# Final block of a graph-attention kernel: last tile normalised in den-scaled form, longer tile-by-tile tail, merged inverse/worst buffer and a lower fallback threshold

A Trainium2 kernel in raw Bass, reviewed for correctness before it was run.

## The reference

~~~python
import numpy as np
import jax
import jax.numpy as jnp
def _softmax(x, axis=-1):
    return jax.nn.softmax(x, axis=axis)
def _gelu(x):
    return jax.nn.gelu(x, approximate=True)
def _silu(x):
    return jax.nn.silu(x)
def _sigmoid(x):
    return jax.nn.sigmoid(x)
def _layernorm(x, axis=-1, eps=1e-05):
    m = jnp.mean(x, axis=axis, keepdims=True)
    v = jnp.var(x, axis=axis, keepdims=True)
    return (x - m) / jnp.sqrt(v + eps)
def _scatter_add(tgt, idx, src, axis=0):
    return tgt.at[idx].add(src)
def _segment_sum(src, seg, n):
    return jax.ops.segment_sum(src, seg, n)
kernel_name = 'mk_adj_resnorm_d1_adj_r2_415a81'
def setup_inputs(seed: int=0):
    np.random.seed(seed)
    _w = jnp.asarray
    def _rec_inputs():
        import jax
        import jax.numpy as jnp
        _gk = jax.random.key(seed)
        x = 0.0002279 + 0.9999 * jax.random.normal(jax.random.fold_in(_gk, 1), (4096, 128), jnp.float32)
        _a = jax.random.bernoulli(jax.random.fold_in(_gk, 2), 0.00195312, (4096, 4096))
        _a = jnp.logical_or(_a, jnp.swapaxes(_a, -1, -2))
        _a = jnp.logical_or(_a, jnp.eye(4096, dtype=bool))
        adj = _a.astype(jnp.int32)
        return (x, adj)
    x, adj = _rec_inputs()
    def _L0_gnn_setup():
        import jax, jax.numpy as jnp
        import numpy as np
        N, D = (4096, 128)
        key = jax.random.key(seed)
        k1, k2, k3 = jax.random.split(key, 3)
        adj = jax.random.randint(k1, (N, N), 0, 2, dtype=jnp.int32)
        emb = jax.random.normal(k2, (N, D), dtype=jnp.float32)
        attn = jax.random.normal(k3, (2 * D, 1), dtype=jnp.float32)
        return {'adj': adj, 'emb': emb, 'attn': attn}
    _L0_gnn_all = _L0_gnn_setup()
    _L0_gnn_in = {k: v for k, v in _L0_gnn_all.items() if k in ('attn',)}
    del _L0_gnn_all
    return {'x': x, 'adj': adj, 'L0_gnn_attn': _L0_gnn_in['attn']}
def reference(x, adj, L0_gnn_attn):
    import jax
    import jax.numpy as jnp
    def _L0_gnn_ref(adj, emb, attn):
        import jax, jax.numpy as jnp
        import numpy as np
        N, D = (4096, 128)
        d = emb.shape[1]
        s_i = emb @ attn[:d]
        s_j = emb @ attn[d:]
        e = jax.nn.leaky_relu(s_i + s_j.T, negative_slope=0.2)
        neg_inf = jnp.float32(-1000000000.0)
        e = e + jnp.where(adj > 0, jnp.float32(0.0), neg_inf)
        alpha = jax.nn.softmax(e, axis=1)
        return alpha @ emb
    x = _layernorm(x + _L0_gnn_ref(adj, x, L0_gnn_attn), axis=-1)
    return x
_drawn_inputs = setup_inputs
def setup_inputs(seed=0):
    import zlib
    import numpy as np
    out = dict(_drawn_inputs(seed))
    spreads = {}
    factors = {}
    for name, (base, spread) in spreads.items():
        noise = np.random.default_rng([zlib.crc32(name.encode()), seed]).standard_normal(out[name].shape)
        drawn = base * np.exp(spread * noise) if base else spread * noise
        out[name] = jnp.asarray(drawn.astype(out[name].dtype))
    for name, factor in factors.items():
        out[name] = (out[name] * factor).astype(out[name].dtype)
    return out
~~~

## The kernel before

This version passed the check below.

Parts that the change does not touch are left out, as marked.

~~~python
import concourse.bass as bass
from concourse import mybir
from contextlib import ExitStack
def gat_kernel(nc: bass.Bass, x: bass.AP, adj: bass.AP, attn: bass.AP, out: bass.AP):
    fp32 = mybir.dt.float32
    i32 = mybir.dt.int32
    u8 = mybir.dt.uint8
    u32 = mybir.dt.uint32
    ALU = mybir.AluOpType
    ACT = mybir.ActivationFunctionType
    X = mybir.AxisListType.X
    P = 128
    N, D = x.shape
    DEN = D - 1
    Q = 4
    B = 32
    K = 4
    F = N // (Q * B * K)
    QC = N // Q
    TILES = N // P
    CHUNKS = TILES
    T = 8
    STRIPES = 4
    SC = CHUNKS // STRIPES
    LOW_HALF = (0, 1)
    HIGH_HALF = (2, 3)
    BLOCKS = TILES // K
    PIECES = 4
    PC = CHUNKS // PIECES
    PF = F // PIECES
    ALL_PIECES = BLOCKS * PIECES
    ORDER = [(n, p) for p in range(PIECES) for n in range(2)] + [(n, p) for n in range(2, BLOCKS) for p in range(PIECES)]
    END = [max(g for g in range(ALL_PIECES) if ORDER[g][0] == n) + 1 for n in range(BLOCKS)]
    RUN = QC // PIECES
    ADJ_SLOTS = 5
    PROD_SLOT = 3
    XT_SLOT = 4
    BYTE_SLOTS = 3
    MASK_SLOTS = 6
    W_SLOTS = 12
    BY_DVE = 1
    SECOND_HALF_AT = 3
    HALVED = (0, 1, 2, 3, 4)
    TURN_AT = 5
    FIRST_TURN_AT = PC - 1
    TURN_BACK_AT = 6
    RESIDUAL_AT = 19
    TAKE_SUMS_AT = [8, 9, 13, 18, 22, 27, 31]
    SUM_ROWS_IN = 3
    Q_PIECES_AT = 6
    NORMALISE_IN = 4
    LAST = 8
    FINAL_GROUPS = [slice(0, 2), slice(2, 3), slice(3, 4)]
    EARLY = len(FINAL_GROUPS) - 2
    FINAL = TILES - K
    NORM_GROUPS = FINAL // K
    S_J_BY_ACT = 2
    SLOPE = 0.2
    EPS = 1e-5
    NEG_INF = -1e9
    LEAST = 1e-37
    MOST = 1e28
    BANK = 512
    RB = N // BANK
    XT_BANK = 4
    MAX_BANK = 4
    WARM_BANK = 2
    ATTN_J_BANK = 0
    ATTN_I_BANK = 1
    S_I_BANK = [3, 2, 1, 0, 5, 6, 7, 4]
    SUM_BANK = [3, 2]
    BACK_BANK = [1, 0]
    X_CUTS = [0, SC, 2 * SC, CHUNKS]
    X_PARTS = len(X_CUTS) - 1
    IN_FLIGHT = 3
    WARM = 14
    adj_v = adj.rearrange("(r f b k) (q u c) -> f u q b k r c", r=Q, f=F, b=B, k=K, q=Q, u=PIECES)
# ... lines 78 to 80 left out
    with ExitStack() as ctx:
        def sb(name, shape, dt):
            return ctx.enter_context(nc.sbuf_tensor(name, shape, dt))
        def sem(name):
            return ctx.enter_context(nc.semaphore(name))
# ... lines 86 to 91 left out
        sums = sb("sums", [P, K * P], fp32)
        neg_last = sb("neg_last", [P, CHUNKS], fp32)
        last_x = sb("last_x", [P, CHUNKS], fp32)
        q_row = sb("q_row", [P, N], fp32)
        unused = sb("unused", [P, K, D], fp32)
        attn_row_in = sb("attn_row_in", [1, 2 * D], fp32)
        attn_iw = sb("attn_iw", [P, P], fp32)
        attn_j = sb("attn_j", [P, D], fp32)
        ident = sb("ident", [P, P], fp32)
        ones = sb("ones", [P, P], fp32)
        s_j = sb("s_j", [P, CHUNKS], fp32)
        below_max = sb("below_max", [P, CHUNKS], fp32)
        r_j = sb("r_j", [P, CHUNKS], fp32)
        d_j = sb("d_j", [P, CHUNKS], fp32)
        smax = sb("smax", [P, 3], fp32)
        rden = sb("rden", [P, T], fp32)
        total = sb("total", [P, T], fp32)
        neg_mean = sb("neg_mean", [P, T], fp32)
        square_sum = sb("square_sum", [P, T], fp32)
        variance = sb("variance", [P, T], fp32)
        half = sb("half", [P, T], fp32)
        rstd = sb("rstd", [P, T], fp32)
        half_moments = sb("half_moments", [P, T, 6], fp32)
        moments = sb("moments", [P, T, 2], fp32)
        deviations = sb("deviations", [P, T], fp32)
        offset = sb("offset", [P, T], fp32)
        eps = sb("eps", [P, 1], fp32)
        worst = sb("worst", [P, T + 2], fp32)
        again = sb("again", [1, 1], i32)
        rows = adj_in[:, :, :, :, :].rearrange("p s k r c -> p s (k r c)")
        adj_rows = rows[:, 0, :]
        scores = rows[:, 1, :].bitcast(fp32)
        leaky = rows[:, 2, :].bitcast(fp32)
        turned = rows[:, 3, :].bitcast(fp32)
        spare = rows[:, 4, :].bitcast(fp32)
        prod = rows[:, PROD_SLOT, :].bitcast(fp32).rearrange("p (c d) -> p c d", d=D)
        xT = rows[:, XT_SLOT, :].bitcast(fp32)
        y = spare[:, 0:2 * D].rearrange("p (s d) -> p s d", d=D)
        attn_row = spare[:, 2 * D:3 * D]
        s_i = spare[:, 3 * D:3 * D + TILES]
        attn_col = spare[:, 4 * D:4 * D + 1]
        neg_max = spare[:, 4 * D + 2:4 * D + 4]
        den = spare[:, 4 * D + 4:4 * D + 6]
# ... lines 135 to 140 left out
        psum = ctx.enter_context(nc.psum_tensor("psum", [P, 8, BANK], fp32))
# ... lines 142 to 184 left out
        mean_ready = sem("mean_ready")
        squares_ready = sem("squares_ready")
        half_moments_ready = sem("half_moments_ready")
        moments_ready = sem("moments_ready")
        last_deviation_ready = sem("last_deviation_ready")
        last_rstd_ready = sem("last_rstd_ready")
        early_out_ready = sem("early_out_ready")
        last_out_ready = sem("last_out_ready")
        early_stored = sem("early_stored")
        last_stored = sem("last_stored")
        variance_ready = sem("variance_ready")
        rstd_ready = sem("rstd_ready")
        offset_ready = sem("offset_ready")
        out_ready = sem("out_ready")
        worst_ready = sem("worst_ready")
        worst_turned = sem("worst_turned")
        worst_found = sem("worst_found")
        again_ready = sem("again_ready")
        inputs_again = sem("inputs_again")
        wide_again = sem("wide_again")
        x_turned = sem("x_turned")
        x_turned_ready = sem("x_turned_ready")
        s_j_in_psum = sem("s_j_in_psum")
        s_j_row_ready = sem("s_j_row_ready")
        s_i_products = sem("s_i_products")
        adj_rows_free = sem("adj_rows_free")
        adj_rows_loaded = sem("adj_rows_loaded")
        score_step = sem("score_step")
        scores_ready = sem("scores_ready")
        probs_ready = sem("probs_ready")
        probs_turned = sem("probs_turned")
# ... lines 216 to 224 left out
        row_stored = sem("row_stored")
        def tile(t):
            return x_raw[:, t, :]
        def load_x(queue, quadrants, part):
# ... lines 229 to 232 left out
        def load_piece(queue, quadrants, g):
# ... lines 234 to 238 left out
            elif g == XT_SLOT:
                queue.wait_ge(s_i_in_psum, RB)
            elif ADJ_SLOTS <= g < ADJ_SLOTS + BY_DVE:
                queue.wait_ge(half_bytes_ready, 1)
# ... lines 243 to 260 left out
        def _(sp):
# ... lines 262 to 270 left out
            for g in range(EARLY, len(FINAL_GROUPS)):
                sp.wait_ge(last_out_ready, g - EARLY + 1)
                for q in LOW_HALF:
                    store_last(sp, g, q, last_stored)
            sp.wait_ge(again_ready, 1)
            with sp.If(sp.value_load(again[0:1, 0:1], min_val=0, max_val=1) > 0):
                sp.wait_ge(stored, 16 * Q * NORM_GROUPS)
                sp.wait_ge(early_stored, 16 * len(HIGH_HALF) * EARLY)
                sp.wait_ge(last_stored, 16 * (Q * len(FINAL_GROUPS) - len(HIGH_HALF) * EARLY))
                sp.dma_start(xi[:], xi_v).then_inc(inputs_again, 16)
                sp.dma_start(attn_col, attn[D:2 * D, :]).then_inc(inputs_again, 16)
                sp.dma_start(attn_row, attn[0:D, :].rearrange("d o -> o d").broadcast_to([P, D])).then_inc(inputs_again, 16)
                with sp.Fori(0, TILES) as t:
                    sp.wait_ge(adj_rows_free, t + 1)
                    sp.dma_start(adj_rows, adj[bass.ds(t * P, P), :]).then_inc(adj_rows_loaded, 16)
            sp.wait_ge(early_stored, 16 * len(HIGH_HALF) * EARLY)
            sp.wait_ge(last_stored, 16 * (Q * len(FINAL_GROUPS) - len(HIGH_HALF) * EARLY))
        @block.gpsimd
        def _(pool):
            nc.gpsimd.memset(ident[:], 0.0).then_inc(ident_zeroed, 1)
            pool.wait_ge(ident_zeroed, 1)
            nc.gpsimd.affine_select(out=ident[:], in_=ident[:], compare_op=ALU.not_equal, fill=1.0, base=0,
                                    pattern=[[-1, P]], channel_multiplier=1).then_inc(consts_ready, 1)
            nc.gpsimd.memset(half[:], -0.5)
            nc.gpsimd.memset(eps[:], EPS)
            nc.gpsimd.memset(rden[:], 0.0)
            nc.gpsimd.memset(worst[:], 0.0).then_inc(worst_ready, 1)
            pool.wait_ge(products_ready, STRIPES)
            nc.gpsimd.tensor_scalar(neg_last[:], x_raw[:, :, DEN], -1.0, 0.0, ALU.mult, ALU.add).then_inc(neg_last_ready, 1)
            pool.wait_ge(neg_last_ready, 1)
            pool.wait_ge(factors_ready, 1)
            nc.gpsimd.tensor_tensor(last_x[:], neg_last[:], d_j[:], ALU.mult).then_inc(last_x_ready, 1)
            for g in range(NORM_GROUPS):
                pool.wait_ge(total_ready, g + 1)
                nc.gpsimd.tensor_scalar(neg_mean[:, 0:K], total[:, 0:K], -1.0 / D, 0.0, ALU.mult, ALU.add).then_inc(mean_ready, 1)
                pool.wait_ge(squares_ready, g + 1)
                nc.gpsimd.tensor_scalar(variance[:, 0:K], square_sum[:, 0:K], 1.0 / D, EPS, ALU.mult, ALU.add).then_inc(variance_ready, 1)
                pool.wait_ge(variance_ready, g + 1)
                nc.gpsimd.tensor_tensor(rstd[:, 0:K], variance[:, 0:K], half[:, 0:K], ALU.pow).then_inc(rstd_ready, 1)
                pool.wait_ge(rstd_ready, g + 1)
                nc.gpsimd.tensor_tensor(offset[:, 0:K], neg_mean[:, 0:K], rstd[:, 0:K], ALU.mult).then_inc(offset_ready, 1)
                pool.wait_ge(out_ready, g + 1)
                for q in range(Q):
                    pool.dma_start(out_v[g, q, :, :],
                                   x_raw[B * q:B * (q + 1), g * K:(g + 1) * K, :].rearrange("b k d -> b (k d)")).then_inc(stored, 16)
            for g, v in enumerate(FINAL_GROUPS[:EARLY]):
                pool.wait_ge(moments_ready, v.stop)
                nc.gpsimd.tensor_scalar(variance[:, v], moments[:, v, 1], 1.0, EPS,
                                        ALU.mult, ALU.add)
                nc.gpsimd.tensor_scalar(neg_mean[:, v], moments[:, v, 0], -1.0, 0.0,
                                        ALU.mult, ALU.add).then_inc(variance_ready, 1)
                pool.wait_ge(variance_ready, NORM_GROUPS + g + 1)
                nc.gpsimd.tensor_tensor(rstd[:, v], variance[:, v], half[:, v], ALU.pow).then_inc(rstd_ready, 1)
                pool.wait_ge(rstd_ready, NORM_GROUPS + g + 1)
                nc.gpsimd.tensor_tensor(offset[:, v], neg_mean[:, v], rstd[:, v], ALU.mult).then_inc(offset_ready, 1)
            for g in range(EARLY):
                pool.wait_ge(early_out_ready, g + 1)
                for q in HIGH_HALF:
                    store_last(pool, g, q, early_stored)
        @block.scalar
        def _(act):
# ... lines 332 to 334 left out
            for m in range(RB):
                act.wait_ge(xT_in_psum, m + 1)
                nc.scalar.copy(xT[:, m * BANK:(m + 1) * BANK], banks[XT_BANK + m % 4][:, :]).then_inc(xT_ready, 1)
                if m == 0:
                    load_piece(act, HIGH_HALF[0:1], 1)
# ... lines 340 to 348 left out
            act.wait_ge(below_max_ready, 1)
            nc.scalar.activation(d_j[:], below_max[:], ACT.Exp, scale=SLOPE).then_inc(factors_ready, 1)
            nc.scalar.activation(r_j[:], below_max[:], ACT.Exp, scale=1 - SLOPE)
            nc.scalar.activation(xj[:, :, DEN], below_max[:], ACT.Exp, scale=SLOPE)
            def q_piece(rb):
                act.wait_ge(s_i_in_psum, rb + 1)
                nc.scalar.activation(q_row[:, rb * BANK:(rb + 1) * BANK], banks[S_I_BANK[rb]][:, :], ACT.Exp,
                                     bias=smax[:, 2:3], scale=SLOPE - 1).then_inc(q_ready, 1)
            def scale_xj(first, stop):
                for c in range(first, stop):
                    nc.scalar.activation(xj[:, c, 0:DEN], x_raw[:, c, 0:DEN], ACT.Identity, bias=last_x[:, c:c + 1],
                                         scale=d_j[:, c:c + 1]).then_inc(xj_scaled, 1)
            def bytes_may_go(g):
                act.wait_ge(adj_loaded[g % ADJ_SLOTS], 16 * Q * (g // ADJ_SLOTS + 1))
# ... lines 363 to 388 left out
            def normalise(g):
# ... lines 390 to 393 left out
                last.then_inc(out_ready, 1)
            act.wait_ge(worst_ready, 1)
            act.wait_ge(max_scaled, 1)
            q_piece(0)
# ... lines 398 to 432 left out
            sum_rows(NORM_GROUPS - 1)
            sum_squares(NORM_GROUPS - 1)
            normalise(NORM_GROUPS - 1)
            act.wait_ge(consts_ready, 1)
            nc.scalar.activation(deviations[:, 0:1], eps[:], ACT.Sqrt).then_inc(last_deviation_ready, 1)
            act.wait_ge(last_deviation_ready, 1)
            def last_normalise(g):
                v = FINAL_GROUPS[g]
                act.wait_ge(offset_ready, NORM_GROUPS + g + 1)
                for t in range(v.start, v.stop):
                    last = nc.scalar.activation(tile(FINAL + t), tile(FINAL + t), ACT.Identity,
                                                bias=offset[:, t:t + 1], scale=rstd[:, t:t + 1])
                last.then_inc(early_out_ready, 1)
            def last_deviations(g):
                v = FINAL_GROUPS[g]
                act.wait_ge(moments_ready, v.stop)
                nc.scalar.activation(deviations[:, v], moments[:, v, 1], ACT.Sqrt, bias=eps[:]).then_inc(last_deviation_ready, 1)
            for g in range(EARLY - 1):
                last_normalise(g)
            last_deviations(EARLY)
            last_normalise(EARLY - 1)
            last_deviations(EARLY + 1)
            for g in range(EARLY, len(FINAL_GROUPS)):
                act.wait_ge(last_out_ready, g - EARLY + 1)
                for q in HIGH_HALF:
                    store_last(act, g, q, last_stored)
            act.wait_ge(stored, 16 * Q * NORM_GROUPS)
            act.wait_ge(again_ready, 1)
            with act.If(act.value_load(again[0:1, 0:1], min_val=0, max_val=1) > 0):
                act.wait_ge(inputs_again, 48)
                with act.Fori(0, TILES // 4) as m:
                    nc.scalar.copy(x_staged.rearrange("p (c d) -> p c d", d=D), xi[:, bass.ds(m * 4, 4), :]).then_inc(staged, 1)
                    act.wait_ge(x_turned, m + 1)
                    nc.scalar.copy(turned[:, bass.ds(m * BANK, BANK)], banks[0][:, :]).then_inc(x_turned_ready, 1)
                with act.Fori(0, RB) as rb:
                    act.wait_ge(s_j_in_psum, rb + 1)
                    nc.scalar.copy(s_j_row[:, bass.ds(rb * BANK, BANK)], banks[0][:, :]).then_inc(s_j_row_ready, 1)
                with act.Fori(0, TILES) as t:
                    act.wait_ge(scores_ready, t + 1)
# ... lines 472 to 474 left out
                    with act.Fori(0, CHUNKS // 4) as m:
                        nc.scalar.copy(probs, scores[:, bass.ds(m * BANK, BANK)]).then_inc(staged, 1)
                        act.wait_ge(probs_turned, t * (CHUNKS // 4) + m + 1)
                        nc.scalar.copy(probs_t, banks[0][:, :]).then_inc(turned_ready, 1)
                    act.wait_ge(mean_again, t + 1)
                    nc.scalar.activation(unused[:, 0, :], y[:, 0, :], ACT.Square, bias=neg_mean[:, 0:1],
                                         accum_out=square_sum[:, 0:1]).then_inc(squares_again, 1)
                    act.wait_ge(squares_again, t + 1)
                    nc.scalar.activation(deviation[:, 0:1], square_sum[:, 0:1], ACT.Sqrt, bias=eps[:],
                                         scale=1.0 / D).then_inc(deviation_ready, 1)
                    act.wait_ge(scale_ready, t + 1)
                    nc.scalar.activation(y[:, 1, :], y[:, 0, :], ACT.Identity, bias=offset[:, 0:1],
                                         scale=deviation[:, 1:2]).then_inc(row_out_ready, 1)
                    act.wait_ge(row_out_ready, t + 1)
                    act.dma_start(out[bass.ds(t * P, P), :], y[:, 1, :]).then_inc(row_stored, 16)
                    act.wait_ge(row_stored, 16 * t + 16)
        @block.vector
        def _(dve):
# ... lines 493 to 496 left out
            def product_of(st):
                c = slice(st * SC, (st + 1) * SC)
                nc.vector.tensor_tensor(prod[:, c, :], x_raw[:, c, :], attn_j[:].unsqueeze(1).broadcast_to([P, SC, D]),
                                        ALU.mult).then_inc(products_ready, 1)
            nc.vector.memset(ones[:], 1.0).then_inc(ones_ready, 1)
            dve.wait_ge(attn_j_in_psum, 1)
            nc.vector.tensor_copy(attn_j[:], banks[ATTN_J_BANK][:, 0:D]).then_inc(attn_j_ready, 1)
            dve.wait_ge(attn_i_in_psum, 1)
            nc.vector.tensor_copy(attn_iw[:], banks[ATTN_I_BANK][:, 0:P]).then_inc(attn_wide, 1)
            dve.wait_ge(attn_j_ready, 1)
            dve.wait_ge(x_loaded[0], 16 * Q)
# ... lines 508 to 517 left out
            dve.wait_ge(s_j_by_act_ready, 1)
            nc.vector.reduce_max(smax[:, 0:1], s_j[:], X).then_inc(row_max_ready, 1)
            dve.wait_ge(max_spread, 1)
            nc.vector.reduce_max(smax[:, 1:2], banks[MAX_BANK][:, 0:P], X).then_inc(max_found, 1)
            dve.wait_ge(max_found, 1)
            nc.vector.tensor_scalar(below_max[:], s_j[:], smax[:, 1:2], None, ALU.subtract).then_inc(below_max_ready, 1)
            nc.vector.tensor_scalar(smax[:, 2:3], smax[:, 1:2], SLOPE - 1, None, ALU.mult).then_inc(max_scaled, 1)
            def turn(g):
                if g >= MASK_SLOTS:
# ... lines 527 to 534 left out
            def first_to_bytes(g):
                dve.wait_ge(adj_loaded[g], 16 * Q)
                nc.vector.tensor_scalar(mask_bytes[:, g, :, :, :], adj_in[:, g, :, :, :], 0.0, None,
                                        ALU.is_gt).then_inc(first_bytes_ready, 1)
            def turn_half(g, f):
                part = slice(f * P, (f + 1) * P)
                src = mask_bytes[:, g % BYTE_SLOTS, :, :, part].bitcast(u32).rearrange("p k r w -> p (k r) w")
                dst = mask_t[:, g % MASK_SLOTS, f, :, :].rearrange("p i k -> p (i k)").bitcast(u32)
                nc.vector.transpose(dst.rearrange("p (r a) -> p r a", a=B), src).then_inc(mask_ready if f else half_mask_ready, 1)
            def first_half():
                part = slice(0, P)
                nc.vector.tensor_scalar(mask_bytes[:, 0, :, :, part], adj_in[:, 0, :, :, part], 0.0, None,
                                        ALU.is_gt).then_inc(half_bytes_ready, 1)
                dve.wait_ge(half_bytes_ready, 1)
                turn_half(0, 0)
            dve.wait_ge(adj_loaded[0], 16 * Q)
            first_half()
            def group_of(n):
                return FINAL_GROUPS if n == BLOCKS - 1 else [slice(0, K)]
            def sums_of(n, t):
                if n == BLOCKS - 1:
                    return banks[(n * K + t) % 8][:, 0:P]
                return banks[BACK_BANK[n % 2]][:, t * P:(t + 1) * P]
            def denominators(n, g):
                v = group_of(n)[g]
                if n < BLOCKS - 1:
                    dve.wait_ge(turned_back, n + 1)
                    den = banks[BACK_BANK[n % 2]].rearrange("p (t d) -> p t d", d=P)[:, :, DEN]
                else:
                    if v.stop < K:
                        dve.wait_ge(tile_summed, v.stop)
                    else:
                        dve.wait_ge(weights_used, (n + 1) * CHUNKS)
                    bank = (n * K + v.start) % 8
                    den = psum[:, bank:bank + v.stop - v.start, DEN]
                nc.vector.tensor_scalar(rden[:, v], den, LEAST, None, ALU.max).then_inc(den_ready, 1)
            def invert(n, g):
                v = group_of(n)[g]
                dve.wait_ge(den_ready, n + g + 1)
                nc.vector.reciprocal(rden[:, v], rden[:, v]).then_inc(rden_ready, 1)
            def add_x(n, g):
                v = group_of(n)[g]
                dve.wait_ge(rden_ready, n + g + 1)
                for t in range(v.start, v.stop):
                    features = tile(n * K + t)[:, 0:DEN]
                    nc.vector.scalar_tensor_tensor(features, sums_of(n, t)[:, 0:DEN], rden[:, t:t + 1],
                                                   features, ALU.mult, ALU.add).then_inc(y_ready, 1)
            def largest_inverse(n):
                dve.wait_ge(rden_ready, n + len(group_of(n)))
                dve.wait_ge(worst_ready, n + 1)
                nc.vector.tensor_tensor(worst[:, 0:T], worst[:, 0:T], rden[:], ALU.max).then_inc(worst_ready, 1)
            def residual(n):
                dve.wait_ge(worst_ready, 1)
                for g in range(len(group_of(n))):
                    denominators(n, g)
                    invert(n, g)
                    add_x(n, g)
                largest_inverse(n)
            def mean_and_variance(g):
                tiles = range(FINAL_GROUPS[g].start, FINAL_GROUPS[g].stop)
                for t in tiles:
                    dve.wait_ge(y_ready, FINAL + t + 1)
                    nc.vector.bn_stats(half_moments[:, t, :], tile(FINAL + t)).then_inc(half_moments_ready, 1)
                for t in tiles:
                    dve.wait_ge(half_moments_ready, t + 1)
                    nc.vector.bn_aggr(moments[:, t, :], half_moments[:, t, :]).then_inc(moments_ready, 1)
            def last_normalise(g):
                v = FINAL_GROUPS[g]
                dve.wait_ge(last_deviation_ready, g - EARLY + 2)
                nc.vector.reciprocal(rstd[:, v], deviations[:, v]).then_inc(last_rstd_ready, 1)
                dve.wait_ge(last_rstd_ready, g - EARLY + 1)
                for t in range(v.start, v.stop):
                    last = nc.vector.tensor_scalar(tile(FINAL + t), tile(FINAL + t), moments[:, t, 0:1], rstd[:, t:t + 1],
                                                   ALU.subtract, ALU.mult)
                last.then_inc(last_out_ready, 1)
            def final_residual(n):
                for g in range(len(FINAL_GROUPS) + 1):
                    if g < len(FINAL_GROUPS):
                        denominators(n, g)
                        invert(n, g)
                        add_x(n, g)
                        mean_and_variance(g)
                    else:
                        largest_inverse(n)
                        dve.wait_ge(worst_ready, n + 2)
                        nc.vector.reduce_max(worst[:, T:T + 1], worst[:, 0:T], X).then_inc(worst_found, 1)
                    if g > EARLY:
                        last_normalise(g - 1)
            def weigh(g, j):
                n, p = ORDER[g]
                c = p * PC + j
                if g * PC + j >= W_SLOTS:
                    dve.wait_ge(weights_used, g * PC + j - W_SLOTS + 1)
                nc.vector.scalar_tensor_tensor(
                    weights[:, slot_of(g * PC + j), :], q_row[:, n * BANK:(n + 1) * BANK], r_j[:, c:c + 1],
                    mask_t[:, g % MASK_SLOTS, j // K, :, j % K],
                    ALU.max, ALU.min).then_inc(weights_ready, 1)
            for g, (n, p) in enumerate(ORDER):
                if p == 0:
                    dve.wait_ge(q_ready, n + 1)
                for j in range(PC):
                    if j == 0 and g in HALVED:
                        dve.wait_ge(half_mask_ready, HALVED.index(g) + 1)
# ... lines 638 to 645 left out
                            dve.wait_ge(first_bytes_ready, 1)
                            turn_half(0, 1)
                        else:
                            dve.wait_ge(bytes_ready, g - BY_DVE + 1)
                            turn_half(g, 1)
                    if j == (FIRST_TURN_AT if g == 0 else TURN_AT) and g + 1 < ALL_PIECES:
                        if g + 1 < BY_DVE:
                            first_to_bytes(g + 1)
                        if g + 1 in HALVED:
                            dve.wait_ge(act_half_ready, HALVED.index(g + 1))
                            turn_half(g + 1, 0)
                        else:
                            turn(g + 1)
            final_residual(BLOCKS - 1)
            dve.wait_ge(worst_turned, 1)
            nc.vector.reduce_max(worst[0:1, T + 1:T + 2], banks[0][0:1, 0:P], X).then_inc(worst_found, 1)
            dve.wait_ge(worst_found, 2)
            nc.vector.tensor_scalar(again[:], worst[0:1, T + 1:T + 2], MOST, None, ALU.is_gt).then_inc(again_ready, 1)
            dve.wait_ge(again_ready, 1)
            with dve.If(dve.value_load(again[0:1, 0:1], min_val=0, max_val=1) > 0):
                dve.wait_ge(inputs_again, 48)
                nc.vector.tensor_scalar(attn_iw[:], ones[:], attn_col, None, ALU.mult).then_inc(wide_again, 1)
                nc.vector.tensor_tensor(leaky.rearrange("p (t d) -> p t d", t=TILES), xi[:],
                                        attn_row.unsqueeze(1).broadcast_to([P, TILES, D]),
                                        ALU.mult).then_inc(s_i_products, 1)
                dve.wait_ge(s_i_products, 1)
                nc.vector.reduce_sum(s_i, leaky.rearrange("p (t d) -> p t d", t=TILES), X).then_inc(adj_rows_free, 1)
                dve.wait_ge(adj_rows_free, 1)
                dve.wait_ge(s_j_row_ready, RB)
                with dve.Fori(0, TILES) as t:
                    nc.vector.tensor_scalar(scores, s_j_row[:], s_i[:, bass.ds(t, 1)], None, ALU.add).then_inc(score_step, 1)
                    dve.wait_ge(score_step, t * 4 + 1)
                    nc.vector.scalar_tensor_tensor(leaky, scores, SLOPE, scores, ALU.mult, ALU.max).then_inc(score_step, 1)
                    dve.wait_ge(score_step, t * 4 + 2)
                    dve.wait_ge(adj_rows_loaded, 16 * t + 16)
                    nc.vector.tensor_scalar(scores, adj_rows, 0.0, NEG_INF, ALU.is_le, ALU.mult).then_inc(adj_rows_free, 1)
                    dve.wait_ge(adj_rows_free, t + 2)
                    nc.vector.tensor_tensor(scores, scores, leaky, ALU.add).then_inc(score_step, 1)
                    dve.wait_ge(score_step, t * 4 + 3)
                    nc.vector.reduce_max(neg_max[:, 0:1], scores, X).then_inc(score_step, 1)
                    dve.wait_ge(score_step, t * 4 + 4)
                    nc.vector.tensor_scalar(neg_max[:, 1:2], neg_max[:, 0:1], -1.0, None, ALU.mult).then_inc(scores_ready, 1)
                    dve.wait_ge(sum_ready, t + 1)
                    nc.vector.reciprocal(den[:, 1:2], den[:, 0:1]).then_inc(row_step, 1)
                    dve.wait_ge(row_step, t * 4 + 1)
                    nc.vector.scalar_tensor_tensor(y[:, 0, :], banks[4][:, 0:D], den[:, 1:2],
                                                   xi[:, bass.ds(t, 1), :].rearrange("p o d -> p (o d)"),
                                                   ALU.mult, ALU.add).then_inc(row_step, 1)
                    dve.wait_ge(row_step, t * 4 + 2)
                    nc.vector.reduce_sum(total[:, 0:1], y[:, 0, :], X).then_inc(row_step, 1)
                    dve.wait_ge(row_step, t * 4 + 3)
                    nc.vector.tensor_scalar(neg_mean[:, 0:1], total[:, 0:1], -1.0 / D, None, ALU.mult).then_inc(mean_again, 1)
                    dve.wait_ge(deviation_ready, t + 1)
                    nc.vector.reciprocal(deviation[:, 1:2], deviation[:, 0:1]).then_inc(row_step, 1)
                    dve.wait_ge(row_step, t * 4 + 4)
                    nc.vector.tensor_tensor(offset[:, 0:1], neg_mean[:, 0:1], deviation[:, 1:2],
                                            ALU.mult).then_inc(scale_ready, 1)
                    dve.wait_ge(row_stored, 16 * t + 16)
        @block.tensor
        def _(pe):
# ... lines 706 to 714 left out
            def turn_x(m):
# ... lines 716 to 719 left out
                for k in range(K):
                    last = nc.tensor.transpose(banks[XT_BANK + m % 4][:, k * P:(k + 1) * P], x_raw[:, m * K + k, :], ident[:])
                last.then_inc(xT_in_psum, 1)
            def s_i_piece(rb):
                pe.wait_ge(attn_wide, 1)
# ... lines 725 to 747 left out
            def turn_back(n):
# ... lines 749 to 751 left out
                else:
                    pe.wait_ge(y_ready, (n - 1) * K)
                for t in range(K):
                    last = nc.tensor.transpose(banks[BACK_BANK[n % 2]][:, t * P:(t + 1) * P], sums[:, t * P:(t + 1) * P], ident[:])
                last.then_inc(turned_back, 1)
            def block_product(g, j):
                n, p = ORDER[g]
                c = p * PC + j
                nc.tensor.matmul(banks[SUM_BANK[n % 2]][:, :], xj[:, c, :], weights[:, slot_of(g * PC + j), :],
                                 start=(c == 0), stop=(c == CHUNKS - 1)).then_inc(weights_used, 1)
            def product(c, t):
                slot = slot_of((BLOCKS - 1) * CHUNKS + c)
                return nc.tensor.matmul(banks[((BLOCKS - 1) * K + t) % 8][:, 0:D], weights[:, slot, t * P:(t + 1) * P],
                                        xj[:, c, :], start=(c == 0), stop=(c == CHUNKS - 1))
            for g, (n, p) in enumerate(ORDER):
                for j in range(PC):
# ... lines 768 to 772 left out
                    if p == 0 and j == 0:
# ... lines 774 to 777 left out
                        else:
                            pe.wait_ge(q_ready, RB)
                    if n < BLOCKS - 1:
                        block_product(g, j)
                    else:
                        for t in range(K):
                            last = product(p * PC + j, t)
                        last.then_inc(weights_used, 1)
                    for m in range(BLOCKS - 1):
                        if g == END[m] and j == TURN_BACK_AT:
                            turn_back(m)
            for t in range(K):
                for c in range(CHUNKS - LAST, CHUNKS):
                    if t == 0:
                        pe.wait_ge(weights_ready, (BLOCKS - 1) * CHUNKS + c + 1)
                    last = product(c, t)
                    if t == K - 1:
                        last.then_inc(weights_used, 1)
                if t < K - 1:
                    last.then_inc(tile_summed, 1)
            pe.wait_ge(worst_found, 1)
            nc.tensor.transpose(banks[0][0:1, 0:P], worst[:, T:T + 1], ident[:]).then_inc(worst_turned, 1)
            pe.wait_ge(again_ready, 1)
            with pe.If(pe.value_load(again[0:1, 0:1], min_val=0, max_val=1) > 0):
                def turn_staged(source, done):
                    for k in range(4):
                        last = nc.tensor.transpose(banks[0][:, k * P:(k + 1) * P], source[:, k * P:(k + 1) * P], ident[:])
                    last.then_inc(done, 1)
                with pe.Fori(0, TILES // 4) as m:
                    pe.wait_ge(staged, m + 1)
                    turn_staged(x_staged, x_turned)
                pe.wait_ge(x_turned_ready, TILES // 4)
                pe.wait_ge(wide_again, 1)
                def s_j_piece(rb):
                    nc.tensor.matmul(banks[0][:, :], attn_iw[:], turned[:, bass.ds(rb * BANK, BANK)],
                                     start=True, stop=True).then_inc(s_j_in_psum, 1)
                s_j_piece(0)
                with pe.Fori(1, RB) as rb:
                    pe.wait_ge(s_j_row_ready, rb)
                    s_j_piece(rb)
                pe.wait_ge(s_j_row_ready, RB)
                def products(m, start=False, stop=False):
                    for k in range(4):
# ... lines 821 to 824 left out
                M = CHUNKS // 4
# ... lines 826 to 839 left out
_INS = ['x', 'adj', 'L0_gnn_attn']
def kernel(**inputs):
# ... lines 842 to 847 left out
    for name in _INS:
        a = _np.ascontiguousarray(inputs[name])
        arrays[f"in_{name}_dram"] = a
        args.append(nc.dram_tensor(f"in_{name}_dram", a.shape, _mybir.dt.from_np(a.dtype), kind="ExternalInput").ap())
    args.append(nc.dram_tensor("out_0_dram", (4096, 128), _mybir.dt.float32, kind="ExternalOutput").ap())
# ... lines 853 to 856 left out
~~~

## The change

The change shortens the tail after the last matmul. For the last tile the residual is formed as den·x + sums, with no wait for a reciprocal. LayerNorm then cancels the factor den, provided epsilon is scaled by den², which the scalar engine computes from the denominator column. The last feature of that tile is lowered by one beforehand, so that a single full-width operation yields den·x there too. The reciprocal is kept only for the range check. It now sits beside the running maximum so that one reduction covers both, and LAST grows to 12 to overlap more of the earlier tiles' work.

~~~diff
--- before.py
+++ after.py
@@ -48,9 +48,9 @@
     TAKE_SUMS_AT = [8, 9, 13, 18, 22, 27, 31]
     SUM_ROWS_IN = 3
     Q_PIECES_AT = 6
     NORMALISE_IN = 4
-    LAST = 8
+    LAST = 12
     FINAL_GROUPS = [slice(0, 2), slice(2, 3), slice(3, 4)]
     EARLY = len(FINAL_GROUPS) - 2
     FINAL = TILES - K
     NORM_GROUPS = FINAL // K
@@ -58,9 +58,9 @@
     SLOPE = 0.2
     EPS = 1e-5
     NEG_INF = -1e9
     LEAST = 1e-37
-    MOST = 1e28
+    MOST = 1e12
     BANK = 512
     RB = N // BANK
     XT_BANK = 4
     MAX_BANK = 4
@@ -103,9 +103,11 @@
         below_max = sb("below_max", [P, CHUNKS], fp32)
         r_j = sb("r_j", [P, CHUNKS], fp32)
         d_j = sb("d_j", [P, CHUNKS], fp32)
         smax = sb("smax", [P, 3], fp32)
-        rden = sb("rden", [P, T], fp32)
+        worst = sb("worst", [P, 2 * T + 2], fp32)
+        rden = worst[:, T:2 * T]
+        eps_den = sb("eps_den", [P, 1], fp32)
         total = sb("total", [P, T], fp32)
         neg_mean = sb("neg_mean", [P, T], fp32)
         square_sum = sb("square_sum", [P, T], fp32)
         variance = sb("variance", [P, T], fp32)
@@ -115,9 +117,8 @@
         moments = sb("moments", [P, T, 2], fp32)
         deviations = sb("deviations", [P, T], fp32)
         offset = sb("offset", [P, T], fp32)
         eps = sb("eps", [P, 1], fp32)
-        worst = sb("worst", [P, T + 2], fp32)
         again = sb("again", [1, 1], i32)
         rows = adj_in[:, :, :, :, :].rearrange("p s k r c -> p s (k r c)")
         adj_rows = rows[:, 0, :]
         scores = rows[:, 1, :].bitcast(fp32)
@@ -196,8 +197,10 @@
         rstd_ready = sem("rstd_ready")
         offset_ready = sem("offset_ready")
         out_ready = sem("out_ready")
         worst_ready = sem("worst_ready")
+        lowered = sem("lowered")
+        eps_den_ready = sem("eps_den_ready")
         worst_turned = sem("worst_turned")
         worst_found = sem("worst_found")
         again_ready = sem("again_ready")
         inputs_again = sem("inputs_again")
@@ -292,13 +295,15 @@
             nc.gpsimd.affine_select(out=ident[:], in_=ident[:], compare_op=ALU.not_equal, fill=1.0, base=0,
                                     pattern=[[-1, P]], channel_multiplier=1).then_inc(consts_ready, 1)
             nc.gpsimd.memset(half[:], -0.5)
             nc.gpsimd.memset(eps[:], EPS)
-            nc.gpsimd.memset(rden[:], 0.0)
             nc.gpsimd.memset(worst[:], 0.0).then_inc(worst_ready, 1)
             pool.wait_ge(products_ready, STRIPES)
             nc.gpsimd.tensor_scalar(neg_last[:], x_raw[:, :, DEN], -1.0, 0.0, ALU.mult, ALU.add).then_inc(neg_last_ready, 1)
             pool.wait_ge(neg_last_ready, 1)
+            pool.wait_ge(xT_in_psum, RB)
+            nc.gpsimd.tensor_scalar(x_raw[:, CHUNKS - 1, DEN:D], x_raw[:, CHUNKS - 1, DEN:D], 1.0, -1.0,
+                                    ALU.mult, ALU.add).then_inc(lowered, 1)
             pool.wait_ge(factors_ready, 1)
             nc.gpsimd.tensor_tensor(last_x[:], neg_last[:], d_j[:], ALU.mult).then_inc(last_x_ready, 1)
             for g in range(NORM_GROUPS):
                 pool.wait_ge(total_ready, g + 1)
@@ -444,16 +449,20 @@
                                                 bias=offset[:, t:t + 1], scale=rstd[:, t:t + 1])
                 last.then_inc(early_out_ready, 1)
             def last_deviations(g):
                 v = FINAL_GROUPS[g]
+                if v.stop == K:
+                    act.wait_ge(weights_used, BLOCKS * CHUNKS)
+                    bank = (BLOCKS * K - 1) % 8
+                    nc.scalar.activation(eps_den[:], banks[bank][:, DEN:D], ACT.Square, scale=EPS ** 0.5).then_inc(eps_den_ready, 1)
+                    act.wait_ge(eps_den_ready, 1)
                 act.wait_ge(moments_ready, v.stop)
-                nc.scalar.activation(deviations[:, v], moments[:, v, 1], ACT.Sqrt, bias=eps[:]).then_inc(last_deviation_ready, 1)
-            for g in range(EARLY - 1):
+                nc.scalar.activation(deviations[:, v], moments[:, v, 1], ACT.Sqrt,
+                                     bias=eps_den[:] if v.stop == K else eps[:]).then_inc(last_deviation_ready, 1)
+            for g in range(EARLY):
                 last_normalise(g)
-            last_deviations(EARLY)
-            last_normalise(EARLY - 1)
-            last_deviations(EARLY + 1)
             for g in range(EARLY, len(FINAL_GROUPS)):
+                last_deviations(g)
                 act.wait_ge(last_out_ready, g - EARLY + 1)
                 for q in HIGH_HALF:
                     store_last(act, g, q, last_stored)
             act.wait_ge(stored, 16 * Q * NORM_GROUPS)
@@ -581,9 +590,9 @@
                                                    features, ALU.mult, ALU.add).then_inc(y_ready, 1)
             def largest_inverse(n):
                 dve.wait_ge(rden_ready, n + len(group_of(n)))
                 dve.wait_ge(worst_ready, n + 1)
-                nc.vector.tensor_tensor(worst[:, 0:T], worst[:, 0:T], rden[:], ALU.max).then_inc(worst_ready, 1)
+                nc.vector.tensor_tensor(worst[:, 0:T], worst[:, 0:T], rden, ALU.max).then_inc(worst_ready, 1)
             def residual(n):
                 dve.wait_ge(worst_ready, 1)
                 for g in range(len(group_of(n))):
                     denominators(n, g)
@@ -606,21 +615,31 @@
                 for t in range(v.start, v.stop):
                     last = nc.vector.tensor_scalar(tile(FINAL + t), tile(FINAL + t), moments[:, t, 0:1], rstd[:, t:t + 1],
                                                    ALU.subtract, ALU.mult)
                 last.then_inc(last_out_ready, 1)
+            def add_scaled_x(n):
+                t = K - 1
+                dve.wait_ge(lowered, 1)
+                dve.wait_ge(weights_used, (n + 1) * CHUNKS)
+                whole = sums_of(n, t)
+                nc.vector.scalar_tensor_tensor(tile(n * K + t), tile(n * K + t), whole[:, DEN:DEN + 1], whole,
+                                               ALU.mult, ALU.add).then_inc(y_ready, 1)
             def final_residual(n):
-                for g in range(len(FINAL_GROUPS) + 1):
-                    if g < len(FINAL_GROUPS):
-                        denominators(n, g)
-                        invert(n, g)
-                        add_x(n, g)
-                        mean_and_variance(g)
-                    else:
-                        largest_inverse(n)
-                        dve.wait_ge(worst_ready, n + 2)
-                        nc.vector.reduce_max(worst[:, T:T + 1], worst[:, 0:T], X).then_inc(worst_found, 1)
-                    if g > EARLY:
-                        last_normalise(g - 1)
+                for g in range(len(FINAL_GROUPS) - 1):
+                    denominators(n, g)
+                    invert(n, g)
+                    add_x(n, g)
+                    mean_and_variance(g)
+                    if g >= EARLY:
+                        last_normalise(g)
+                add_scaled_x(n)
+                mean_and_variance(len(FINAL_GROUPS) - 1)
+                denominators(n, len(FINAL_GROUPS) - 1)
+                invert(n, len(FINAL_GROUPS) - 1)
+                dve.wait_ge(rden_ready, n + len(FINAL_GROUPS))
+                dve.wait_ge(worst_ready, n + 1)
+                nc.vector.reduce_max(worst[:, 2 * T:2 * T + 1], worst[:, 0:2 * T], X).then_inc(worst_found, 1)
+                last_normalise(len(FINAL_GROUPS) - 1)
             def weigh(g, j):
                 n, p = ORDER[g]
                 c = p * PC + j
                 if g * PC + j >= W_SLOTS:
@@ -657,11 +676,11 @@
                         else:
                             turn(g + 1)
             final_residual(BLOCKS - 1)
             dve.wait_ge(worst_turned, 1)
-            nc.vector.reduce_max(worst[0:1, T + 1:T + 2], banks[0][0:1, 0:P], X).then_inc(worst_found, 1)
+            nc.vector.reduce_max(worst[0:1, 2 * T + 1:2 * T + 2], banks[0][0:1, 0:P], X).then_inc(worst_found, 1)
             dve.wait_ge(worst_found, 2)
-            nc.vector.tensor_scalar(again[:], worst[0:1, T + 1:T + 2], MOST, None, ALU.is_gt).then_inc(again_ready, 1)
+            nc.vector.tensor_scalar(again[:], worst[0:1, 2 * T + 1:2 * T + 2], MOST, None, ALU.is_gt).then_inc(again_ready, 1)
             dve.wait_ge(again_ready, 1)
             with dve.If(dve.value_load(again[0:1, 0:1], min_val=0, max_val=1) > 0):
                 dve.wait_ge(inputs_again, 48)
                 nc.vector.tensor_scalar(attn_iw[:], ones[:], attn_col, None, ALU.mult).then_inc(wide_again, 1)
@@ -795,9 +814,9 @@
                         last.then_inc(weights_used, 1)
                 if t < K - 1:
                     last.then_inc(tile_summed, 1)
             pe.wait_ge(worst_found, 1)
-            nc.tensor.transpose(banks[0][0:1, 0:P], worst[:, T:T + 1], ident[:]).then_inc(worst_turned, 1)
+            nc.tensor.transpose(banks[0][0:1, 0:P], worst[:, 2 * T:2 * T + 1], ident[:]).then_inc(worst_turned, 1)
             pe.wait_ge(again_ready, 1)
             with pe.If(pe.value_load(again[0:1, 0:1], min_val=0, max_val=1) > 0):
                 def turn_staged(source, done):
                     for k in range(4):
~~~

## The check

The check is the build for the chip, then a run in the instruction-level simulator with its race detector on. The run must end, and the outputs must be finite and agree with the reference within bounds. The ways it can end:

A. it passes
B. a data race: two accesses to the same memory (SBUF, PSUM or DRAM) that nothing orders, a PSUM bank conflict among them
C. a semaphore race: a wait that different increments can meet, or an increment or clear that is not ordered with a wait and can change what the wait sees
D. deadlock or hang: instructions wait on each other for ever, whether the build finds the cycle, the simulator stops, or the run times out
E. NaN or inf turns up in an output or on the way
F. wrong values: finite, but they differ from the reference by more than the check allows
G. a read of memory that was never written or still holds another tile's data, or an access out of bounds
H. the build refuses the kernel: no space, an operand or instruction that the hardware rules do not allow, or a check of the builder such as low-precision accumulation
I. the chip stops the program with an error

## The review, before the run

**Algebra.** For features below DEN, `add_scaled_x` gives den·x + sums. At column DEN it gives den·(x−1) + den = den·x. Variance scales by den², and `Square` with `scale=EPS ** 0.5` gives den²·EPS. Safe.

**Lowering x_raw[:, 31, 127].**
- DVE's products are covered by `products_ready, STRIPES`.
- Pool's own read is covered by `neg_last_ready`.
- The PE transposes are covered by `xT_in_psum, RB`.
- `scale_xj` reads only `0:DEN`, which is disjoint.
- DVE waits on `lowered`.
- ACT passes all eight `xT_in_psum` waits before `factors_ready`, so Pool's new wait closes no cycle.
- The fallback reloads `xi` from DRAM.

**LAST = 12 with W_SLOTS = 12.** The deferred weights are numbers 244..255. Weight 255 needs `weights_used` ≥ 244, and PE reaches 244 before the tail. They fit exactly, with no deadlock, if the omitted skip is keyed to LAST. `turn_back(6)` falls at g=28, j=6, before the deferred range. `weights_used` ends at 256 and `tile_summed` at 3.

**Counts.**
- `y_ready` is 28+2+1+1 = 32, against a wait of FINAL+4 = 32.
- `half_moments_ready` and `moments_ready` reach 4.
- `den_ready` and `rden_ready` reach 10.
- `worst_ready` is 1+7 = 8, equal to n+1.
- `last_deviation_ready` is 1, 2, 3 against waits of 2 and 3.
- `last_out_ready` reaches 2.
- ACT now runs `last_normalise(0)` first. That needs Pool's `offset_ready` 8, which needs only `moments_ready` 2, so there is no cycle.

**worst/rden.** The memset covers all 18 columns before `worst_ready`. The final maximum reads 0:16 after rden is complete. Columns 16 and 17 are used consistently by DVE and PE. Safe.

**Operands.** `scalar_tensor_tensor` has one PSUM tensor, one PSUM pointer scalar and one SBUF tensor. A pointer scalar does not count toward the one-PSUM-tensor limit.

**PSUM bank 7, the place that deserves the least trust.** The last tile's sums lie in bank (7·4+3)%8 = 7. Two engines now read that bank after the same event:
- DVE: `dve.wait_ge(weights_used, (n + 1) * CHUNKS)`, then `scalar_tensor_tensor(..., whole[:, DEN:DEN + 1], whole, ...)`. Later `denominators` reads column DEN of the same bank.
- ACT: `act.wait_ge(weights_used, BLOCKS * CHUNKS)`, then `activation(eps_den[:], banks[bank][:, DEN:D], ACT.Square, ...)`.

Both wait for 256 and both cover all four quadrants. Nothing orders one against the other. `moments_ready` 4 is waited on only after ACT's read, and DVE waits for `last_deviation_ready` 3 only in `last_normalise(2)`, after its own reads. `last_out_ready` 1 orders ACT's read after the previous tile but not against DVE's reads.

The Trainium skill's "PSUM — Partial Sum Buffer" states that two different engines on one bank and quadrant at once raise a collision, read against read included. In the visible earlier code DVE and ACT take their data from different banks or in an ordered sequence, so this exposure is new. An ordinary byte race needs a write and would let it through. A bank-conflict check that follows the hardware rule would not. A repair is to put ACT's read behind `y_ready` 32 and `denominators` behind `eps_den_ready`, or to take both denominators from one SBUF copy.

**Fallback threshold.** s_j has a deviation near 11.3 and a maximum near 40, with about 17 neighbours per row. Some rows have a best neighbour more than 27.6 below the maximum, so 1/den exceeds 1e12. `MOST = 1e12` therefore probably sends the real input through the slow path, which 1e28 did not. Its visible waits are consistent: stores finish before `inputs_again`, and `score_step` and `row_step` advance four per trip. It should cost time rather than correctness, but it is less exercised code. Without it, tile 31 would have den² near 1e-28, still normal fp32.

Chances: A 0.40, B 0.46, C 0.02, D 0.03, E 0.01, F 0.03, G 0.01, H 0.03, I 0.01.

Forecast: B

## The result

The version failed with a data race.

~~~text
PsumBankConflict: PSUM bank conflict (core 0): Activation READ(psum) and the earlier DVE READ(psum) both use PSUM bank 7, partitions 0-31, and nothing orders them: the earlier instruction is DVE instruction #376 and engine Activation is only synchronized with DVE instructions through #372. Two engines may not access one 2048-byte PSUM bank within the same 32-partition quadrant at the same time, reads included and whether or not their bytes overlap (here partitions 0-127 on DVE and 0-127 on Activation): the bank is one single-ported RAM per partition and the hardware does not arbitrate. On trn2 the NEFF runs to completion and NRT reports TRAINIUM_NC_ERROR_TYPE_PSUM_COLLISION (NRT_EXEC_COMPLETED_WITH_ERR, code 1004), a colliding read can return corrupted data and a colliding Activation or DVE write is mostly dropped; measured for every pairing of a PE write, an Activation read or write and a DVE read or write in one block, clean across quadrants and across banks. Order the two with a semaphore wait, or put them on different banks. (neuron-cc's scheduler fences such pairs, in a pass concourse does not run; Tile serializes the accesses to each PSUM bank.)
Prior Instruction I-1778 : DVE TensorScalarPtr wait:S[weights_used]>=256 out=[dt.float32@worst_set+11:[[18, 128], [1, 1]]] in=[dt.float32@psum_set+3711:[[4096, 128], [512, 1]], 0.0000000000000000000000000000000000001] op0=AluOpType.max reverse0=False op1=AluOpType.bypass reverse1=False apply_transpose=False is_tensor_scalar_addr=False is_scalar_tensor_tensor=False is_tensor_tensor_scan=False negate_second_output=False  update:S[den_ready]++1
Current Instruction I-852 : ACT Activation wait:S[weights_used]>=256 out=[dt.float32@eps_den_set:[[1, 128], [1, 1]]] in=[dt.float32@psum_set+3711:[[4096, 128], [1, 1]], 0, 0.0031622776601683794, 0] func=ActivationFunctionType.Square  update:S[eps_den_ready]++1
~~~

## The repair

A later version passed the same check. Against the failing version:

~~~diff
--- before.py
+++ after.py
@@ -445,19 +445,19 @@
                 v = FINAL_GROUPS[g]
                 act.wait_ge(offset_ready, NORM_GROUPS + g + 1)
                 for t in range(v.start, v.stop):
                     last = nc.scalar.activation(tile(FINAL + t), tile(FINAL + t), ACT.Identity,
                                                 bias=offset[:, t:t + 1], scale=rstd[:, t:t + 1])
                 last.then_inc(early_out_ready, 1)
             def last_deviations(g):
                 v = FINAL_GROUPS[g]
                 if v.stop == K:
-                    act.wait_ge(weights_used, BLOCKS * CHUNKS)
+                    act.wait_ge(y_ready, TILES)
                     bank = (BLOCKS * K - 1) % 8
                     nc.scalar.activation(eps_den[:], banks[bank][:, DEN:D], ACT.Square, scale=EPS ** 0.5).then_inc(eps_den_ready, 1)
                     act.wait_ge(eps_den_ready, 1)
                 act.wait_ge(moments_ready, v.stop)
                 nc.scalar.activation(deviations[:, v], moments[:, v, 1], ACT.Sqrt,
                                      bias=eps_den[:] if v.stop == K else eps[:]).then_inc(last_deviation_ready, 1)
             for g in range(EARLY):
                 last_normalise(g)
             for g in range(EARLY, len(FINAL_GROUPS)):
@@ -627,18 +627,19 @@
                 for g in range(len(FINAL_GROUPS) - 1):
                     denominators(n, g)
                     invert(n, g)
                     add_x(n, g)
                     mean_and_variance(g)
                     if g >= EARLY:
                         last_normalise(g)
                 add_scaled_x(n)
                 mean_and_variance(len(FINAL_GROUPS) - 1)
+                dve.wait_ge(eps_den_ready, 1)
                 denominators(n, len(FINAL_GROUPS) - 1)
                 invert(n, len(FINAL_GROUPS) - 1)
                 dve.wait_ge(rden_ready, n + len(FINAL_GROUPS))
                 dve.wait_ge(worst_ready, n + 1)
                 nc.vector.reduce_max(worst[:, 2 * T:2 * T + 1], worst[:, 0:2 * T], X).then_inc(worst_found, 1)
                 last_normalise(len(FINAL_GROUPS) - 1)
             def weigh(g, j):
                 n, p = ORDER[g]
                 c = p * PC + j
~~~

## Which parts matter

Each of these was run through the same check:

- only the part of the repair at lines 454 to 454 (from `act.wait_ge(weights_used, BLOCKS * CHUNKS)`) of the failing version: failed with a data race, as before
- only the part of the repair at lines 636 to 636 (from `denominators(n, len(FINAL_GROUPS) - 1)`) of the failing version: failed with a data race, as before

## Why

The fault is two engines reading one PSUM bank with nothing to order them. The last tile's sums are in bank (7·4 + 3) % 8 = 7. Before the change, the tail's reads of that bank shown here were all on DVE. The change adds a scalar-engine read in `last_deviations`, for the group whose `v.stop == K`:

`act.wait_ge(weights_used, BLOCKS * CHUNKS)`
`nc.scalar.activation(eps_den[:], banks[bank][:, DEN:D], ACT.Square, scale=EPS ** 0.5)`

DVE reads the same bank twice. `add_scaled_x` reads `whole` and its column DEN. `denominators(n, len(FINAL_GROUPS) - 1)` then reads column DEN again. All three reads are released by `weights_used` reaching 8·32 = 256. That value orders each of them after the matmuls, but not one against another.

The tool's operands fit. Both inputs are `psum_set+3711`, and 7·512 + 127 = 3711, which is bank 7, column DEN. The DVE output `worst_set+11` is `rden` column 3, since `rden` starts at T = 8. So the reported DVE instruction is `denominators` for the last group.

The tool says Activation is synchronised with DVE through #372, while the read is #376. The last wait on DVE that ACT passes before the Square is `last_out_ready` ≥ 1, signalled by the last operation of `last_normalise(1)`. Four DVE operations follow it: the `add_scaled_x` operation, `bn_stats`, `bn_aggr` and the `denominators` operation. If those are #373 to #376, the numbers match; the tool does not print that list.

In the other direction, DVE first waits for something later than the Square in `last_normalise(2)`, through `last_deviation_ready`. Both of its reads of the bank come before that.

The repair has two lines, and each orders one pair:

- `act.wait_ge(y_ready, TILES)` puts ACT's read after `add_scaled_x`. `y_ready` gets 7·4 + 2 + 1 + 1 = 32 increments, so 32 is reached only when that operation completes. It had itself waited for `weights_used` 256, so the order after the matmuls is kept.
- `dve.wait_ge(eps_den_ready, 1)` before the last `denominators` puts DVE's second read after ACT's.

The chain is `add_scaled_x`, then Square, then `denominators`. It closes no cycle, because the DVE work that ACT needs up to the Square all comes before that wait.

The runs of parts show that both lines are needed: each alone still failed with a data race. By the code, the first alone leaves the Square against `denominators`, which is the reported pair. The second alone leaves the Square against `add_scaled_x`. The messages of those two runs are not printed, so which pair each reported is inferred.

This is a cure: the Square and each of DVE's two reads of the bank are now ordered by a semaphore tied to the completion of the earlier one. `LAST = 12`, `MOST = 1e12`, the joining of `rden` with `worst`, and the lowered feature have nothing to do with the fault; all stay in the version that passed.

The evidence does not settle whether the reads really overlapped in simulated time, why the tool named the second DVE read rather than the first, what the added waits cost, or whether the fallback path ran.

## On a chip

It could do harm. The Trainium skill's page "PSUM — Partial Sum Buffer" reports that a ScalarE read and a VectorE read of one bank and quadrant, when they overlap, raise `PSUM_COLLISION` with status 1004 and mostly return wrong data, which here could spoil `eps_den`, the last tile's values or its `rden`. That measurement used 16 back-to-back accesses per engine; whether these few short reads would overlap on a given run is not shown.

## The review in hindsight

The review was right, and named the failing pair. The deciding step was listing who waits on the same event for bank 7: "Both wait for 256 and both cover all four quadrants. Nothing orders one against the other." It then checked the later waits in both directions instead of stopping at the shared semaphore. It also named both DVE reads, and its first repair, "put ACT's read behind `y_ready` 32 and `denominators` behind `eps_den_ready`", is the one that passed.

Its weakness was confidence. With the missing order fully traced, it still gave A 0.40, because it left open whether the check covers a pair of reads.

The claim that `MOST = 1e12` "probably sends the real input through the slow path" is an estimate that no run above confirms or refutes.

## What to carry to other kernels

When a change adds a PSUM read on another engine or moves one there, list every access to that bank by the engines already using it, and look for a semaphore wait, tied to the completion of the earlier access, between the new read and each of them, reads against reads included. Two engines released by the same semaphore value are ordered by it after the producer but not against each other. If the new read falls between two reads of the other engine, it needs a wait on each side: here either wait alone still failed.
